# A change to a kernel

A Trainium2 kernel in Tile for eight cores. Each change is traced through the code before it is run; then its result is given, and at the end why.

## The reference

~~~python
import numpy as np
import jax
import jax.numpy as jnp
def _softmax(x, axis=-1):
    return jax.nn.softmax(x, axis=axis)
def _gelu(x):
    return jax.nn.gelu(x, approximate=True)
def _silu(x):
    return jax.nn.silu(x)
def _sigmoid(x):
    return jax.nn.sigmoid(x)
def _layernorm(x, axis=-1, eps=1e-05):
    m = jnp.mean(x, axis=axis, keepdims=True)
    v = jnp.var(x, axis=axis, keepdims=True)
    return (x - m) / jnp.sqrt(v + eps)
def _scatter_add(tgt, idx, src, axis=0):
    return tgt.at[idx].add(src)
def _segment_sum(src, seg, n):
    return jax.ops.segment_sum(src, seg, n)
kernel_name = 'mk_prb_d1_jaxref_r2_11a9bf'
def setup_float32(seed: int=0):
    np.random.seed(seed)
    _w = jnp.asarray
    def _L0_attn_setup():
        import jax, jax.numpy as jnp
        import numpy as np
        B, S, E = (2, 1024, 512)
        H, W_SIZE = (16, 128)
        D = E // H
        key = jax.random.key(0)
        ks = jax.random.split(key, 7)
        std = 1.0 / np.sqrt(E)
        return {'x': jax.random.normal(ks[0], (B, S, E), dtype=jnp.float32), 'Wq': jax.random.normal(ks[1], (E, E), dtype=jnp.float32) * std, 'bq': jax.random.normal(ks[2], (E,), dtype=jnp.float32) * std, 'Wk': jax.random.normal(ks[3], (E, E), dtype=jnp.float32) * std, 'bk': jax.random.normal(ks[4], (E,), dtype=jnp.float32) * std, 'Wv': jax.random.normal(ks[5], (E, E), dtype=jnp.float32) * std, 'bv': jax.random.normal(ks[6], (E,), dtype=jnp.float32) * std}
    _L0_attn_in = _L0_attn_setup()
    def _L0_ffn_setup():
        import math
        import jax, jax.numpy as jnp
        import numpy as np
        CAPACITY_FACTOR = 1.25
        key = jax.random.key(0)
        ks = jax.random.split(key, 5)
        B, S, H, F, E = (4, 2048, 512, 512, 32)
        scale_in = 1.0 / math.sqrt(H)
        scale_mid = 1.0 / math.sqrt(F)
        return {'x': jax.random.normal(ks[0], (B, S, H), dtype=jnp.float32), 'w_router': jax.random.normal(ks[1], (H, E), dtype=jnp.float32) * scale_in, 'w_gate': jax.random.normal(ks[2], (E, H, F), dtype=jnp.float32) * scale_in, 'w_up': jax.random.normal(ks[3], (E, H, F), dtype=jnp.float32) * scale_in, 'w_down': jax.random.normal(ks[4], (E, F, H), dtype=jnp.float32) * scale_mid}
    _L0_ffn_in = _L0_ffn_setup()
    _d = {'L0_attn_x': _L0_attn_in['x'], 'L0_attn_Wq': _L0_attn_in['Wq'], 'L0_attn_bq': _L0_attn_in['bq'], 'L0_attn_Wk': _L0_attn_in['Wk'], 'L0_attn_bk': _L0_attn_in['bk'], 'L0_attn_Wv': _L0_attn_in['Wv'], 'L0_attn_bv': _L0_attn_in['bv'], 'L0_ffn_w_router': _L0_ffn_in['w_router'], 'L0_ffn_w_gate': _L0_ffn_in['w_gate'], 'L0_ffn_w_up': _L0_ffn_in['w_up'], 'L0_ffn_w_down': _L0_ffn_in['w_down']}
    _x0 = _d['L0_attn_x']
    _d['L0_attn_x'] = jax.random.normal(jax.random.fold_in(jax.random.key(0), 1), (8, 1024, 512), dtype=_x0.dtype)
    del _x0
    return _d
def reference_float32(L0_attn_x, L0_attn_Wq, L0_attn_bq, L0_attn_Wk, L0_attn_bk, L0_attn_Wv, L0_attn_bv, L0_ffn_w_router, L0_ffn_w_gate, L0_ffn_w_up, L0_ffn_w_down):
    def _L0_attn_ref(x, Wq, bq, Wk, bk, Wv, bv):
        import jax, jax.numpy as jnp
        import numpy as np
        B, S, E = (2, 1024, 512)
        H, W_SIZE = (16, 128)
        D = E // H
        b, s, e = x.shape
        scale = jnp.float32(D) ** (-0.5)
        q = (x @ Wq.T + bq).reshape(b, H, s, D)
        k = (x @ Wk.T + bk).reshape(b, H, s, D)
        v = (x @ Wv.T + bv).reshape(b, H, s, D)
        i = jnp.arange(s)[:, None]
        j = jnp.arange(s)[None, :]
        mask = (j >= i - W_SIZE) & (j < i + W_SIZE)
        qk = jnp.einsum('bhid,bhjd->bhij', q, k)
        scores = jnp.where(mask, qk, 0.0) * scale
        probs = jax.nn.softmax(scores, axis=-1)
        out = jnp.einsum('bhij,bhjd->bhid', probs, v)
        out = out.transpose(0, 2, 1, 3).reshape(b, s, e)
        return out
    def _L0_ffn_ref(x, w_router, w_gate, w_up, w_down):
        import math
        import jax, jax.numpy as jnp
        import numpy as np
        CAPACITY_FACTOR = 1.25
        B, S, H = x.shape
        E = w_gate.shape[0]
        T = B * S
        C = int(math.ceil(CAPACITY_FACTOR * T / E))
        xt = x.reshape(T, H)
        logits = xt @ w_router
        probs = jax.nn.softmax(logits, axis=-1)
        top1 = jnp.argmax(probs, axis=-1)
        gate = jnp.take_along_axis(probs, top1[:, None], axis=1)[:, 0]
        onehot = jax.nn.one_hot(top1, E, dtype=jnp.int32)
        pos = jnp.cumsum(onehot, axis=0)[jnp.arange(T), top1] - 1
        accepted = pos < C
        slot = jnp.where(accepted, top1 * C + pos, E * C)
        buf = jnp.zeros((E * C + 1, H), dtype=x.dtype).at[slot].set(xt)
        buf = buf[:E * C].reshape(E, C, H)
        g = jnp.einsum('ech,ehf->ecf', buf, w_gate)
        u = jnp.einsum('ech,ehf->ecf', buf, w_up)
        y = jnp.einsum('ecf,efh->ech', jax.nn.silu(g) * u, w_down)
        out_tok = y.reshape(E * C, H)[jnp.clip(slot, 0, E * C - 1)]
        out_tok = jnp.where(accepted[:, None], out_tok * gate[:, None], 0.0)
        return (xt + out_tok).reshape(B, S, H)
    x = L0_attn_x
    xn = _layernorm(x, axis=-1)
    x = x + _L0_attn_ref(xn, L0_attn_Wq, L0_attn_bq, L0_attn_Wk, L0_attn_bk, L0_attn_Wv, L0_attn_bv) + _L0_ffn_ref(xn, L0_ffn_w_router, L0_ffn_w_gate, L0_ffn_w_up, L0_ffn_w_down)
    return x
_drawn_inputs = setup_float32
def setup_float32(seed=0):
    import zlib
    import numpy as np
    out = dict(_drawn_inputs(seed))
    spreads = {}
    factors = {'L0_attn_Wq': 2.833, 'L0_attn_bq': 8.0, 'L0_attn_bk': 8.0, 'L0_attn_bv': 8.0}
    for name, (base, spread) in spreads.items():
        noise = np.random.default_rng([zlib.crc32(name.encode()), seed]).standard_normal(out[name].shape)
        drawn = base * np.exp(spread * noise) if base else spread * noise
        out[name] = jnp.asarray(drawn.astype(out[name].dtype))
    for name, factor in factors.items():
        out[name] = (out[name] * factor).astype(out[name].dtype)
    return out
def setup_inputs():
    return {k: jnp.asarray(v).astype(jnp.bfloat16) for k, v in setup_float32(0).items()}
def reference(**inputs):
    out = reference_float32(**{k: v.astype(jnp.float32) for k, v in inputs.items()})
    return jax.tree.map(lambda v: v.astype(jnp.bfloat16), out)
~~~

## The kernel

This version passes the check below. Parts that the changes do not touch are left out, as marked.

~~~python
from contextlib import ExitStack
import concourse.bass as bass
import concourse.tile as tile
from concourse import mybir
from concourse.kernels.custom_comms.operand import get_peer_info
from concourse.libnrt import ArmIdentity
from concourse.masks import make_identity
BF = mybir.dt.bfloat16
F32 = mybir.dt.float32
I32 = mybir.dt.int32
U32 = mybir.dt.uint32
ALU = mybir.AluOpType
ACTF = mybir.ActivationFunctionType
AX = mybir.AxisListType
P = 128
NB = 8
E = 512
H = 16
D = 32
NE = 32
EL = 4
C = 320
CR = 321
G8 = [list(range(8))]
SCALE = float(D) ** -0.5
CORES = {}
# ... lines 27 to 29 left out
def input_shard_spec():
    shard = ("core_a", "core_b", "hbm")
    return {
        "L0_ffn_w_gate": (shard, None, None),
        "L0_ffn_w_up": (shard, None, None),
        "L0_ffn_w_down": (shard, None, None),
    }
def kernel(tc, ins, outs):
# ... lines 38 to 45 left out
    with ctx:
        const = ctx.enter_context(tc.tile_pool(name="const", bufs=1))
        big = ctx.enter_context(tc.tile_pool(name="big", bufs=1))
        work = ctx.enter_context(tc.tile_pool(name="work", bufs=2))
        ppool = ctx.enter_context(tc.tile_pool(name="pp", bufs=4))
        spsum = ctx.enter_context(tc.tile_pool(name="sps", bufs=2, space=bass.MemoryType.PSUM))
        mpsum = ctx.enter_context(tc.tile_pool(name="mps", bufs=4, space=bass.MemoryType.PSUM))
        def mm_tile(shape, dt=F32):
            return mpsum.tile(shape, dt, name="mm", tag="mm")
        man = ctx.enter_context(tc.manual_schedule(engines={mybir.EngineType.PE, mybir.EngineType.Activation,
                                                            mybir.EngineType.DVE, mybir.EngineType.Pool}))
        wr = const.tile([P, 4, NE], BF, name="wr")
        nc.scalar.dma_start(out=wr[:], in_=ins["L0_ffn_w_router"][:, :].rearrange("(t p) e -> p t e", p=P))
        xs = big.tile([P, NB, E], BF, name="xs")
# ... lines 60 to 64 left out
        wall = ppool.tile([P, 3, 4, E], BF, name="wall", tag="pt")
        for m, n in enumerate(("Wq", "Wk", "Wv")):
            nc.sync.dma_start(out=wall[:, m], in_=ins["L0_attn_" + n][:, :].rearrange("(t p) k -> p t k", p=P))
        braw = const.tile([16, 3, D], BF, name="braw")
        for m, n in enumerate(("bq", "bk", "bv")):
            nc.sync.dma_start(out=braw[:, m, :], in_=ins["L0_attn_" + n][:].rearrange("(c d) -> c d", d=D))
        arena = big.tile([P, 34816], BF, name="arena")
        wexp = arena[:, 0:24576].rearrange("p (e m t f) -> p e m t f", e=EL, m=3, t=4)
        xg = arena[:, 24576:29696].rearrange("p (g f) -> p g f", g=10)
        xgT = arena[:, 29696:34816].rearrange("p (t s) -> p t s", t=4)
# ... lines 75 to 81 left out
        def load_experts(which, behind):
            for el, k in which:
                n = ("w_gate", "w_up", "w_down")[k]
                d = nc.sync.dma_start(out=wexp[:, el, k], in_=ins["L0_ffn_" + n][el, :, :].rearrange("(t p) f -> p t f", p=P))
                if behind is None:
                    continue
                tc.add_manual_dep(d.ins, behind.ins.name, mybir.DependencyInfo(mybir.DependencyClass.Sync, mybir.DependencyReason.DATA),
                                  reason="leave the queues to more urgent transfers")
        load_experts([(0, 0), (0, 1)], None)
        ident = const.tile([P, P], BF, name="ident")
        make_identity(nc, ident[:])
        ones = const.tile([P, P], BF, name="ones")
        nc.vector.memset(ones[:], 1.0)
        warm = const.tile([P, 1], F32, name="warm")
        nc.vector.memset(warm[:], 0.0)
        nc.scalar.activation(out=warm[:], in_=warm[:], func=ACTF.Exp)
        desc32 = const.tile([P, NE], F32, name="desc32")
        nc.gpsimd.iota(desc32[:], pattern=[[-1, NE]], base=NE, channel_multiplier=0, allow_small_or_imprecise_dtypes=True)
        i8 = const.tile([P, 8], F32, name="i8")
        nc.gpsimd.iota(i8[:], pattern=[[1, 8]], base=0, channel_multiplier=0, allow_small_or_imprecise_dtypes=True)
        mhalf = const.tile([P, NB], F32, name="mhalf")
        nc.gpsimd.memset(mhalf[:], -0.5)
        tri = const.tile([P, P], BF, name="tri")
        nc.gpsimd.affine_select(out=tri[:], in_=ones[:], pattern=[[1, P]], compare_op=ALU.is_gt, fill=0.0,
                                base=0, channel_multiplier=-1)
        iotap = const.tile([P, 1], F32, name="iotap")
        nc.gpsimd.iota(iotap[:], pattern=[[0, 1]], base=0, channel_multiplier=1, allow_small_or_imprecise_dtypes=True)
        nc.gpsimd.iota(lo_ref, pattern=[[1, 64], [0, 64]], base=0, channel_multiplier=0, allow_small_or_imprecise_dtypes=True)
        descb = const.tile([P, NE], BF, name="descb")
        nc.vector.tensor_copy(descb[:], desc32[:])
        identf = const.tile([P, P], F32, name="identf")
        nc.vector.tensor_copy(identf[:], ident[:])
        myc = const.tile([P, EL], F32, name="myc")
        nc.vector.tensor_copy(myc[:], desc32[:, bass.ds(pid_v * EL, EL)])
        slot0 = const.tile([P, 1], F32, name="slot0")
        nc.vector.tensor_scalar(out=slot0[:], in0=myc[:, 0:1], scalar1=512.0, scalar2=None, op0=ALU.mult)
        before = const.tile([P, 8], F32, name="before")
        nc.vector.tensor_copy(before[:, 0:1], i8[:, bass.ds(pid_v, 1)])
        nc.vector.tensor_scalar(out=before[:], in0=i8[:], scalar1=before[:, 0:1], scalar2=None, op0=ALU.is_lt)
        for _ in range(7):
            idle = mm_tile([P, 4, P])
            nc.tensor.matmul(idle[:], lhsT=ones[:], rhs=ones[:].unsqueeze(1).to_broadcast([P, 4, P]), start=True, stop=True)
        csum = mm_tile([P, NE])
        for kt in range(4):
            nc.tensor.matmul(csum[:], lhsT=ones[:], rhs=wr[:, kt, :], start=(kt == 0), stop=(kt == 3))
        wc = const.tile([P, 4, NE], F32, name="wc")
        csb = const.tile([P, NE], F32, name="csb")
        nc.vector.tensor_scalar(out=csb[:], in0=csum[:], scalar1=-1.0 / E, scalar2=None, op0=ALU.mult)
        nc.vector.tensor_tensor(out=wc[:], in0=wr[:], in1=csb[:].unsqueeze(1).to_broadcast([P, 4, NE]), op=ALU.add)
        whi = const.tile([P, 4, NE], BF, name="whi")
        nc.vector.tensor_copy(whi[:], wc[:])
        wlo = const.tile([P, 4, NE], BF, name="wlo")
        nc.vector.tensor_tensor(out=wlo[:], in0=wc[:], in1=whi[:], op=ALU.subtract)
        xT = ppool.tile([P, 4, NB * P], BF, name="xT", tag="pt")
        logit = big.tile([P, NB, NE], F32, name="logit")
        mx = big.tile([P, NB], F32, name="mx")
        m2 = big.tile([P, NB], F32, name="m2")
        t0 = big.tile([P, NB, NE], BF, name="t0")
        oneh = big.tile([P, NB, NE], BF, name="oneh")
        xn = big.tile([P, NB, E], BF, name="xn", tag="xn")
        xnT = big.tile([P, 4, NB * P], BF, name="xnT")
        st = big.tile([P, NB, 6], F32, name="st")
        mv = big.tile([P, NB, 2], F32, name="mv")
        rs = big.tile([P, NB], F32, name="rs")
        def raw_transposes(blk):
            pt = mm_tile([P, 4, P], BF)
            for kt in range(4):
                nc.tensor.transpose(pt[:, kt, :], xs[:, blk, kt * P:(kt + 1) * P], ident[:])
            nc.scalar.copy(xT[:, :, blk * P:(blk + 1) * P], pt[:])
        lg = spsum.tile([P, NB, NE], F32, name="lg", tag="sp")
        def route(blk):
            for kt in range(4):
                for w in (whi, wlo):
                    nc.tensor.matmul(lg[:, blk, :], lhsT=xT[:, kt, blk * P:(blk + 1) * P], rhs=w[:, kt, :],
                                     start=(kt == 0 and w is whi), stop=(kt == 3 and w is wlo))
        def choose():
            nc.vector.tensor_reduce(out=mx[:], in_=lg[:], axis=AX.X, op=ALU.max)
            nc.vector.tensor_tensor(out=t0[:], in0=lg[:], in1=mx[:].unsqueeze(2).to_broadcast([P, NB, NE]), op=ALU.is_equal)
            nc.vector.tensor_tensor(out=t0[:], in0=t0[:], in1=descb[:].unsqueeze(1).to_broadcast([P, NB, NE]), op=ALU.mult)
            nc.vector.tensor_reduce(out=m2[:], in_=t0[:], axis=AX.X, op=ALU.max)
            nc.vector.tensor_tensor(out=oneh[:], in0=t0[:], in1=m2[:].unsqueeze(2).to_broadcast([P, NB, NE]), op=ALU.is_equal)
        def rstd(dst, var, n):
            nc.gpsimd.tensor_scalar(out=dst, in0=var, scalar1=1e-5, scalar2=None, op0=ALU.add)
            nc.gpsimd.tensor_tensor(out=dst, in0=dst, in1=mhalf[:, 0:n], op=ALU.pow)
        def normalise(b):
            nc.vector.tensor_scalar(out=xn[:, b, :], in0=xs[:, b, :], scalar1=mv[:, b, 0:1], scalar2=rs[:, b:b + 1],
                                    op0=ALU.subtract, op1=ALU.mult)
        def xn_transposes(b, eng):
            pt = mm_tile([P, 4, P], BF)
            for kt in range(4):
                nc.tensor.transpose(pt[:, kt, :], xn[:, b, kt * P:(kt + 1) * P], ident[:])
            eng(xnT[:, :, b * P:(b + 1) * P], pt[:])
        wT = ppool.tile([P, 3, 4, E], BF, name="wT", tag="pt")
        vT = ppool.tile([P, 4, NB * P], BF, name="vT", tag="pt")
        def w_transposes(m, kt, eng):
            pt = mm_tile([P, 4, P], BF)
            for et in range(4):
                nc.tensor.transpose(pt[:, et, :], wall[:, m, et, kt * P:(kt + 1) * P], ident[:])
            eng(wT[:, m, kt, :], pt[:].rearrange("p a b -> p (a b)"))
        act_copy, dve_copy = nc.scalar.copy, nc.vector.tensor_copy
        raw_transposes(0)
# ... lines 183 to 199 left out
        rstd(rs[:, 6:8], mv[:, 6:8, 1], 2)
        nc.gpsimd.iota(hi_ref, pattern=[[8, 4], [1, 5], [0, 64]], base=0, channel_multiplier=0, allow_small_or_imprecise_dtypes=True)
        nc.gpsimd.iota(c_ref, pattern=[[0, 20], [1, 64]], base=0, channel_multiplier=0, allow_small_or_imprecise_dtypes=True)
        w_transposes(0, 0, act_copy)
        w_transposes(0, 1, act_copy)
# ... lines 205 to 214 left out
        bias16 = const.tile([P, 3, 16], F32, name="bias16")
        brep = const.tile([16, 3, 4, D], BF, name="brep")
# ... lines 217 to 222 left out
        comb = const.tile([104, 2, 10], F32, name="comb")
# ... lines 224 to 228 left out
        qT = big.tile([P, 4, NB * P], BF, name="qT")
        kT = big.tile([P, 4, NB * P], BF, name="kT")
        xv = xnT[:].rearrange("p k (q j t) -> p k q j t", q=4, j=4)
        def project(m, dst, c0):
            dv = dst[:].rearrange("p q (t c) -> p c q t", c=16)
            pt = mm_tile([P, 2, 4, 64])
            for c2 in range(2):
                for kt in range(4):
                    for j in range(4):
                        nc.tensor.matmul(pt[32 * j:32 * j + 32, c2, :, :],
                                         lhsT=wT[:, m, kt, (c0 + c2) * D:(c0 + c2 + 1) * D],
                                         rhs=xv[:, kt, :, j, :], start=(kt == 0), stop=(kt == 3))
            for c2 in range(2):
                c = c0 + c2
                if m == 2 and c2:
                    nc.vector.tensor_scalar(out=dv[:, c], in0=pt[:, c2], scalar1=bias16[:, m, c:c + 1], scalar2=None, op0=ALU.add)
                else:
                    nc.scalar.activation(out=dv[:, c], in_=pt[:, c2], func=ACTF.Identity, bias=bias16[:, m, c:c + 1])
        units = [(0, qT, c0) for c0 in range(0, 16, 2)] + [(1, kT, c0) for c0 in range(0, 16, 2)] + [(2, vT, c0) for c0 in range(0, 16, 2)]
        def qk(n):
            for _ in range(n):
                if units:
                    project(*units.pop(0))
        choose()
        qk(1)
# ... lines 254 to 260 left out
        pay = big.tile([NB, P + NE], F32, name="pay")
        nc.vector.tensor_copy(pay[:, 0:P], ct[:])
        paid = nc.vector.tensor_copy(pay[:, P:P + NE], cn[:])
        rec = big.tile([NB, 8, P + NE], F32, name="rec")
# ... lines 265 to 273 left out
        selcol = const.tile([P, NB, 40], BF, name="selcol")
# ... lines 275 to 278 left out
        far8 = const.tile([40, 3, NB], F32, name="far8")
        far = const.tile([40, NB, P], BF, name="far")
        stk = const.tile([40, 2, 8 * (D + 1)], BF, name="stk")
        hi40 = const.tile([40, 2, 8 * (D + 1)], BF, name="hi40")
        v1 = big.tile([P, NB, H, D + 1], BF, name="v1")
        nc.gpsimd.memset(far8[:], 0.0)
        nc.gpsimd.memset(stk[:], 0.0)
        for r0 in (0, 32):
            nc.gpsimd.iota(far8[r0:r0 + 8, 0, :], pattern=[[1, NB]], base=0, channel_multiplier=-1, allow_small_or_imprecise_dtypes=True)
            fr = far8[r0:r0 + 8]
            nc.gpsimd.tensor_tensor(out=fr[:, 1], in0=fr[:, 0], in1=fr[:, 0], op=ALU.mult)
            nc.gpsimd.tensor_scalar(out=fr[:, 2], in0=fr[:, 1], scalar1=1.5, scalar2=None, op0=ALU.is_ge)
        nc.gpsimd.memset(v1[:, :, :, D:D + 1], 1.0)
        tks = big.tile([104, 64], F32, name="tks")
# ... lines 293 to 296 left out
        eqm = big.tile([P, 64, EL], BF, name="eqm")
        nc.vector.tensor_tensor(out=eqm[:], in0=cps[:].unsqueeze(2).to_broadcast([P, 64, EL]),
                                in1=myc[:].unsqueeze(1).to_broadcast([P, 64, EL]), op=ALU.is_equal)
        qk(1)
        tot = mm_tile([64, EL])
        for el in range(EL):
            nc.tensor.matmul(tot[:, el:el + 1], lhsT=eqm[:, :, el], rhs=ones[:, 0:1], start=True, stop=True)
        slb = big.tile([P, 64], F32, name="slb")
        nc.vector.tensor_scalar(out=slb[:], in0=cps[:], scalar1=-512.0, scalar2=slot0[:, 0:1], op0=ALU.mult, op1=ALU.add)
        totm = big.tile([64, 64, EL], BF, name="totm")
        nc.vector.tensor_tensor(out=totm[:], in0=tri[0:64, 0:64].unsqueeze(2).to_broadcast([64, 64, EL]),
                                in1=tot[:].unsqueeze(1).to_broadcast([64, 64, EL]), op=ALU.mult)
        qk(1)
        pos = mm_tile([P, 64, EL])
        nc.tensor.matmul(pos[:], lhsT=tri[:], rhs=eqm[:], start=True, stop=False)
        nc.tensor.matmul(pos[:], lhsT=ones[0:64, :], rhs=totm[:], start=False, stop=True)
        selp = big.tile([P, NB, NE], F32, name="selp")
        posm = selp[:].rearrange("p b (c e) -> p (b c) e", e=EL)
        nc.vector.scalar_tensor_tensor(out=posm, in0=pos[:], scalar=511.0, in1=eqm[:], op0=ALU.min, op1=ALU.mult)
        red = big.tile([P, 64], F32, name="red")
        nc.vector.tensor_reduce(out=red[:], in_=posm, axis=AX.X, op=ALU.add)
        sli = big.tile([P, 64], I32, name="sli")
        nc.vector.tensor_tensor(out=sli[:], in0=red[:], in1=slb[:], op=ALU.add)
        hii = big.tile([P, 64], I32, name="hii")
        nc.vector.tensor_scalar(out=hii[:], in0=sli[:], scalar1=6, scalar2=None, op0=ALU.logical_shift_right)
        hif = big.tile([P, 64], BF, name="hif")
# ... lines 323 to 327 left out
        loi = big.tile([P, 64], I32, name="loi")
        nc.vector.tensor_scalar(out=loi[:], in0=sli[:], scalar1=63, scalar2=None, op0=ALU.bitwise_and)
        lof = big.tile([P, 64], BF, name="lof")
# ... lines 331 to 346 left out
        for o in range(2):
            nc.tensor.matmul(ti[64 * o:64 * o + 64, :], lhsT=tks[:], rhs=comb[:, o, :], start=True, stop=True)
        idx = big.tile([P, 10], U32, name="idx")
        nc.vector.tensor_copy(idx[:], ti[:])
        onesf = const.tile([1, P], F32, name="onesf")
        nc.vector.memset(onesf[:], 1.0)
        cb = big.tile([1, 8, NE], F32, name="cb")
        cbs = big.tile([1, NE], F32, name="cbs")
        bmys = big.tile([P, 1, NE], F32, name="bmys")
        gpos = big.tile([P, NB], F32, name="gpos")
        yrow = big.tile([P, NB], U32, name="yrow")
        gs = big.tile([P, NB], F32, name="gs")
        gate = big.tile([P, NB], F32, name="gate")
        def result_rows():
            nc.vector.tensor_tensor(out=cb[:], in0=rec[0:1, :, P:P + NE], in1=before[0:1, :].unsqueeze(2).to_broadcast([1, 8, NE]), op=ALU.mult)
            nc.vector.tensor_reduce(out=cbs[:], in_=cb[:].rearrange("p c e -> p e c"), axis=AX.X, op=ALU.add)
            bmy = mm_tile([P, NE])
            nc.tensor.matmul(bmy[:], lhsT=onesf[:], rhs=cbs[:], start=True, stop=True)
            nc.vector.tensor_copy(bmys[:, 0], bmy[:])
            pc = mm_tile([P, NB, NE])
            for b in range(NB - 1):
                nc.tensor.matmul(pc[:, b + 1:NB, :], lhsT=ones[:],
                                 rhs=oneh[:, b:b + 1, :].to_broadcast([P, NB - 1 - b, NE]),
                                 start=(b == 0), stop=False, skip_group_check=True)
            nc.tensor.matmul(pc[:], lhsT=tri[:], rhs=oneh[:], start=False, stop=True, skip_group_check=True)
            nc.vector.tensor_tensor(out=selp[:], in0=pc[:], in1=bmys[:].to_broadcast([P, NB, NE]), op=ALU.add)
        def result_rows2():
            nc.vector.tensor_tensor(out=selp[:], in0=selp[:], in1=oneh[:], op=ALU.mult)
            nc.vector.tensor_reduce(out=gpos[:], in_=selp[:], axis=AX.X, op=ALU.add)
            nc.vector.tensor_scalar(out=gpos[:], in0=gpos[:], scalar1=float(C), scalar2=float(CR * NE), op0=ALU.min, op1=ALU.add)
            nc.vector.scalar_tensor_tensor(out=yrow[:], in0=m2[:], scalar=-float(CR), in1=gpos[:], op0=ALU.mult, op1=ALU.add)
            ex = selp
            nc.vector.tensor_tensor(out=ex[:], in0=logit[:], in1=mx[:].unsqueeze(2).to_broadcast([P, NB, NE]), op=ALU.subtract)
            nc.vector.tensor_tensor(out=ex[:], in0=ex[:], in1=rs[:].unsqueeze(2).to_broadcast([P, NB, NE]), op=ALU.mult)
            nc.scalar.activation(out=ex[:], in_=ex[:], func=ACTF.Exp)
            nc.vector.tensor_reduce(out=gs[:], in_=ex[:], axis=AX.X, op=ALU.add)
            nc.vector.reciprocal(gate[:], gs[:])
        stm = big.tile([P, 10, 6], F32, name="stm")
        mvm = big.tile([P, 10, 2], F32, name="mvm")
        rsm = big.tile([P, 10], F32, name="rsm")
        def gather(g0, g1):
            for g in range(g0, g1):
                last = nc.gpsimd.indirect_dma_start(out=xg[:, g, :], out_offset=None, in_=xflat,
                                                    in_offset=bass.IndirectOffsetOnAxis(ap=idx[:, g:g + 1], axis=0))
            return last
        def row_stats(g0, g1):
            for g in range(g0, g1):
                nc.vector.bn_stats(stm[:, g, :], xg[:, g, :])
                last = nc.vector.bn_aggr(mvm[:, g, :], stm[:, g, :])
            rstd(rsm[:, g0:g1], mvm[:, g0:g1, 1], g1 - g0)
            return last
        def row_norm(g0, g1):
            res = []
            for g in range(g0, g1):
                xq = work.tile([P, E], BF, name="xq", bufs=3)
                nc.vector.tensor_scalar(out=xq[:], in0=xg[:, g, :], scalar1=mvm[:, g, 0:1], scalar2=rsm[:, g:g + 1],
                                        op0=ALU.subtract, op1=ALU.mult)
                res.append((g, xq))
            return res
        def row_transposes(rows):
            for g, xq in rows:
                pt = mm_tile([P, 4, P], BF)
                for kt in range(4):
                    nc.tensor.transpose(pt[:, kt, :], xq[:, kt * P:(kt + 1) * P], ident[:])
                nc.vector.tensor_copy(xgT[:, :, g * P:(g + 1) * P], pt[:])
        rsum = logit[:, 0:4, :].rearrange("p a (b c d e) -> p (a b) c d e", b=2, c=2, e=1)
        base = xs
        pts = {}
        def p_tile(jb):
            if 2 <= jb < 5:
                return arena[:, (jb - 2) * 6144:(jb - 1) * 6144].rearrange("p (h i) -> p h i", h=H)
            t = ppool.tile([P, H, 3 * P], BF, name="pt", tag="pt")
            return t[:]
        def s_pair(jb, q):
            i0 = max(jb - 1, 0)
            n = (min(jb + 2, NB) - i0) * P
            if q == 0:
                pts[jb] = p_tile(jb)
            pt = pts[jb]
            sps = [spsum.tile([P, 2, 512], F32, name="sp", tag="sp") for _ in range(2)]
            for r in range(4):
                nc.tensor.matmul(sps[r // 2][:, r % 2, 0:n], lhsT=kT[r * D:(r + 1) * D, q, jb * P:(jb + 1) * P],
                                 rhs=qT[r * D:(r + 1) * D, q, i0 * P:i0 * P + n], start=True, stop=True)
            c0 = (i0 - jb + 1) * P
            for u in range(2):
                h = 4 * q + 2 * u
                nc.scalar.activation(out=pt[:, h:h + 2, c0:c0 + n], in_=sps[u][:, :, 0:n], func=ACTF.Exp, scale=SCALE)
            if q % 2:
                hs = slice(4 * q - 4, 4 * q + 4)
                if jb > 0:
                    nc.gpsimd.affine_select(out=pt[:, hs, 0:P], in_=pt[:, hs, 0:P], pattern=[[0, 8], [1, P]],
                                            compare_op=ALU.is_gt, fill=1.0, base=0, channel_multiplier=-1)
                if jb < NB - 1:
                    nc.gpsimd.affine_select(out=pt[:, hs, 2 * P:3 * P], in_=pt[:, hs, 2 * P:3 * P], pattern=[[0, 8], [-1, P]],
                                            compare_op=ALU.is_ge, fill=1.0, base=0, channel_multiplier=1)
        def pv(ib):
            at = work.tile([P, 2, 8, D], BF, name="at")
            for hh in range(2):
                po = mm_tile([P, 8, D + 1])
                nc.tensor.matmul(po[:], lhsT=far[:, ib, :], rhs=stk[:, hh, :], start=True, stop=False, skip_group_check=True)
                for hl in range(8):
                    h = hh * 8 + hl
                    for kb in range(max(ib - 1, 0), min(ib + 2, NB)):
                        cc0 = (ib - kb + 1) * P
                        nc.tensor.matmul(po[:, hl, :], lhsT=pts[kb][:, h, cc0:cc0 + P], rhs=v1[:, kb, h, :],
                                         start=False, stop=(hl == 7 and kb == min(ib + 1, NB - 1)), skip_group_check=True)
                ri = rsum[:, ib, hh]
                nc.vector.reciprocal(ri, po[:, :, D:D + 1])
                nc.vector.tensor_tensor(out=at[:, hh], in0=po[:, :, 0:D], in1=ri.to_broadcast([P, 8, D]), op=ALU.mult)
                if hh:
                    nc.vector.tensor_tensor(out=base[:, ib, :], in0=at[:].rearrange("p a h d -> p (a h d)"), in1=base[:, ib, :], op=ALU.add)
                if s_todo and (s_todo[0][0] < 7 or ib > 1):
                    s_some()
        s_todo = [(jb, q) for jb in range(NB) for q in range(4)]
        def s_some(n=1):
            for _ in range(n):
                if s_todo:
                    s_pair(*s_todo.pop(0))
        gather(0, 6)
        qk(1)
        w_transposes(2, 0, act_copy)
        result_rows()
        qk(1)
        w_transposes(2, 1, act_copy)
        row_stats(0, 3)
        later = gather(6, 10)
        qk(1)
        w_transposes(2, 2, act_copy)
        qk(1)
        w_transposes(2, 3, act_copy)
        load_experts([(2, 0), (2, 1), (2, 2), (3, 0), (3, 1), (3, 2)], later)
        ybuf = nc.dram_tensor("ybuf", [8, EL, CR, E], BF)
        rows = row_norm(0, 3)
        row_transposes(rows)
        while len(units) > 8:
            qk(1)
        result_rows2()
        row_stats(3, 5)
        def values():
            vs = [mm_tile([40, 8 * (D + 1)]) for _ in range(2)]
            for jb in range(NB + 1):
                if jb < NB:
                    pt = mm_tile([P, 4, P], BF)
                    for q in range(4):
                        nc.tensor.transpose(pt[:, q, :], vT[:, q, jb * P:(jb + 1) * P], ident[:])
                    nc.vector.tensor_copy(v1[:, jb, :, 0:D], pt[:].rearrange("p q (j d) -> p (q j) d", d=D))
                if jb > 0:
                    for hh in range(2):
                        nc.tensor.matmul(vs[hh][:], lhsT=selcol[:, jb - 1, :], rhs=v1[:, jb - 1, hh * 8:(hh + 1) * 8, :],
                                         start=(jb == 1), stop=(jb == NB))
                if jb % 3 == 1:
                    s_some()
            for hh in range(2):
                nc.vector.tensor_copy(hi40[:, hh, :], vs[hh][:])
                nc.vector.tensor_copy(stk[0:8, hh, :], hi40[0:8, hh, :])
                nc.vector.tensor_tensor(out=stk[32:40, hh, :], in0=vs[hh][32:40, :], in1=hi40[32:40, hh, :], op=ALU.subtract)
        def down(el, hv, dst, pieces, ys):
            with tc.collective(replica_groups=G8, shared_outs=[dst], sems=len(pieces), stream="y") as cc:
                for (ca, cb), sem in zip(pieces, cc.sems):
                    for c in range(ca, cb):
                        down_piece(el, c, hv, ys)
                    d = dst[:, :, ca * E:cb * E]
                    cc.remote_dma_broadcast_einops(d, ys[:, ca:cb].rearrange("p c h -> p (c h)"), remote_sem=sem,
                                                   repeat="R p f -> S R p f")
                    cc.wait_inc(sem, 16, acquire=[d])
        def down_piece(el, c, hv, ys):
            if True:
                py = mm_tile([P, E])
                for ft in range(4):
                    nc.tensor.matmul(py[0:107, :], lhsT=hv[:, ft, c, :], rhs=wexp[:, el, 2, ft, :], start=(ft == 0), stop=(ft == 3))
                if c == 0 or (c == 2 and el < EL - 1):
                    s_some()
                if c == 1:
                    nc.scalar.copy(ys[:, c, :], py[0:107, :])
                else:
                    nc.vector.tensor_copy(ys[:, c, :], py[0:107, :])
        for el in range(EL):
            hT = work.tile([P, 4, CR], BF, name="hT")
            nc.vector.memset(hT[:, :, C:CR], 0.0)
            for ft in range(4):
                pg = mm_tile([P, C])
                for kt in range(4):
                    nc.tensor.matmul(pg[:], lhsT=wexp[:, el, 0, kt, ft * P:(ft + 1) * P], rhs=xgT[:, kt, el * C:(el + 1) * C],
                                     start=(kt == 0), stop=(kt == 3))
                pu = mm_tile([P, C])
                for kt in range(4):
                    nc.tensor.matmul(pu[:], lhsT=wexp[:, el, 1, kt, ft * P:(ft + 1) * P], rhs=xgT[:, kt, el * C:(el + 1) * C],
                                     start=(kt == 0), stop=(kt == 3))
                th = work.tile([P, C], BF, name="th")
                nc.scalar.activation(out=th[:], in_=pg[:], func=ACTF.Tanh, scale=0.5)
                sg = work.tile([P, C], BF, name="sg")
                nc.vector.scalar_tensor_tensor(out=sg[:], in0=th[:], scalar=1.0, in1=pg[:], op0=ALU.add, op1=ALU.mult)
                nc.vector.scalar_tensor_tensor(out=hT[:, ft, 0:C], in0=sg[:], scalar=0.5, in1=pu[:], op0=ALU.mult, op1=ALU.mult)
                if ft < 2 or (ft == 2 and el in (1, 3)):
                    s_some()
                if el in (1, 2):
                    b = (el - 1) * 4 + ft
                    nc.gpsimd.tensor_tensor(out=xs[:, b, :], in0=xs[:, b, :], in1=xn[:, b, :], op=ALU.add)
                if ft == 3 and el == 1:
                    nc.gpsimd.tensor_copy(far[:], far8[:, 2, :].unsqueeze(2).to_broadcast([40, NB, P]))
                if ft == 1 and el < EL - 1:
                    rows = row_norm(*((3, 5), (5, 8), (8, 10))[el])
            if el < EL - 1:
                row_transposes(rows)
            qk((2, 3, 3, 0)[el])
            if el < 3:
                s_some()
            ys = work.tile([107, 3, E], BF, name="ys", bufs=1)
            hv = hT[:].rearrange("p t (m c) -> p t c m", c=3)
            dst = ybuf[:, el, :, :].rearrange("r (m c) h -> r m (c h)", c=3)
            pieces = ((0, 1), (1, 3)) if el == EL - 1 else ((0, 3),)
            down(el, hv, dst, pieces, ys)
            if el < 2:
                row_stats(*((5, 8), (8, 10))[el])
        yga = big.tile([P, 4, E], BF, name="yga")
        ygb = big.tile([P, 4, E], BF, name="ygb", tag="xn")
        def gather_results(ib):
            nc.gpsimd.indirect_dma_start(out=(yga if ib < 4 else ygb)[:, ib % 4, :], out_offset=None, in_=ybuf[:, :, :, :].rearrange("r e s h -> (r e s) h"),
                                         in_offset=bass.IndirectOffsetOnAxis(ap=yrow[:, ib:ib + 1], axis=0))
        def finish_tile(cc, s, ib):
            bs = base[:, ib, :]
            nc.vector.scalar_tensor_tensor(out=slots[ib][:, 0, :], in0=(yga if ib < 4 else ygb)[:, ib % 4, :], scalar=gate[:, ib:ib + 1], in1=bs,
                                           op0=ALU.mult, op1=ALU.add)
            send_tile(cc, s, ib, slots[ib][:, 0, :])
        def send_tile(cc, s, ib, bs, local=None):
# ... lines 572 to 580 left out
                        cc.wait_entry_barrier(synchronizes=[])
                    if local is not None:
                        nc.gpsimd.tensor_copy(local, bs)
                    n = sum(bin(get_peer_info(CORES[root + k], arm.pa).peer_dma_mask).count("1") for k in range(1, 8))
                    cc.wait_inc(s, n, acquire=[slots[ib][:, 1:8]])
            nc.sync.dma_start(out=out[:, ib * P:(ib + 1) * P, :].rearrange("b p e -> p b e"), in_=slots[ib])
        def pv_next(ib):
            while s_todo and s_todo[0][0] <= ib + 1:
                s_some()
            pv(ib)
        slots = [recv[:, 0], recv[:, 1], recv[:, 2], recv[:, 3], xnT[:].rearrange("p k (r f) -> p (k r) f", f=E),
                 pts[1].rearrange("p h i -> p (h i)")[:, 0:8 * E].rearrange("p (r f) -> p r f", f=E)]
        slots += [arena[:, k:k + 8 * E].rearrange("p (r f) -> p r f", f=E) for k in (0, 6144)]
        rounds = ((0, 5), (5, 3))
        qk(9)
        for ib0, n in rounds:
            with tc.collective(replica_groups=G8, shared_outs=slots[ib0:ib0 + n], sems=n, stream=("o", ib0), alternate_barrier_sems=True) as cc:
                if ib0 == 0:
                    values()
                    gather_results(0)
                    pv_next(0)
                    gather_results(1)
                for ib in range(ib0, ib0 + n):
                    finish_tile(cc, cc.sems[ib - ib0], ib)
                    if ib + 2 < NB:
                        gather_results(ib + 2)
                    if ib + 1 < NB:
                        pv_next(ib + 1)
        good = t0[:, 0:4, :].rearrange("p a b -> p (a b)")
        nc.vector.tensor_scalar(out=good, in0=logit[:, 0:4, :].rearrange("p a b -> p (a b)"), scalar1=1e-30, scalar2=None, op0=ALU.is_ge)
        gp = mm_tile([NB, NB * H])
        nc.tensor.matmul(gp[:], lhsT=ones[:, 0:NB], rhs=good, start=True, stop=True)
        gf = pay[:, 0:16]
        nc.vector.tensor_reduce(out=gf[:, 0:1], in_=gp[:], axis=AX.X, op=ALU.add)
        nc.vector.tensor_copy(gf[:, 1:16], gf[:, 0:1].to_broadcast([NB, 15]))
# ... lines 616 to 620 left out
        gm = const.tile([NB, 1], F32, name="gm")
        nc.vector.tensor_reduce(out=gm[:], in_=gr[:, :, 0], axis=AX.X, op=ALU.min)
        unsafe = const.tile([NB, 1], I32, name="unsafe")
        nc.vector.tensor_scalar(out=unsafe[:], in0=gm[:], scalar1=float(P * NB * H), scalar2=None, op0=ALU.is_lt)
        fb = ppool.tile([P, 3072], F32, name="fb", tag="pt")
        fo = ppool.tile([P, NB, E], BF, name="fo", tag="pt")
# ... lines 627 to 637 left out
        def exact_tile(ib):
            nc.sync.dma_start(out=xf, in_=x[bass.ds(pid_sp, 1), ib * P:(ib + 1) * P, :].rearrange("o p e -> p (o e)"))
            for hh in range(2):
                fp = mm_tile([P, 8, D + 1])
                nc.tensor.matmul(fp[:], lhsT=far[:, ib, :], rhs=stk[:, hh, :], start=True, stop=True)
                nc.vector.tensor_copy(fs[:, hh * 8:hh * 8 + 8, :], fp[:])
            j0, j1 = max(ib - 1, 0), min(ib + 2, NB)
            n = (j1 - j0) * P
            for h in range(H):
                q, r = divmod(h, 4)
                sp = mm_tile([P, 384])
                nc.tensor.matmul(sp[:, 0:n], lhsT=qT[r * D:(r + 1) * D, q, ib * P:(ib + 1) * P],
                                 rhs=kT[r * D:(r + 1) * D, q, j0 * P:j1 * P], start=True, stop=True)
                nc.vector.tensor_scalar(out=sv[:, 0:n], in0=sp[:, 0:n], scalar1=SCALE, scalar2=None, op0=ALU.mult)
                if ib > 0:
                    nc.gpsimd.affine_select(out=sv[:, 0:P], in_=sv[:, 0:P], pattern=[[1, P]], compare_op=ALU.is_ge, fill=0.0,
                                            base=0, channel_multiplier=-1)
                if ib < NB - 1:
                    nc.gpsimd.affine_select(out=sv[:, n - P:n], in_=sv[:, n - P:n], pattern=[[-1, P]], compare_op=ALU.is_gt, fill=0.0,
                                            base=0, channel_multiplier=1)
                nc.vector.tensor_reduce(out=nm, in_=sv[:, 0:n], axis=AX.X, op=ALU.max)
                nc.vector.tensor_scalar(out=nm, in0=nm, scalar1=0.0, scalar2=-1.0, op0=ALU.max, op1=ALU.mult)
                nc.scalar.activation(out=pb[:, 0:n], in_=sv[:, 0:n], func=ACTF.Exp, bias=nm)
                nc.scalar.activation(out=e0, in_=nm, func=ACTF.Exp)
# ... lines 662 to 664 left out
                nc.vector.tensor_copy(pT[:, 0:n], tp[:, 0:n])
                po = mm_tile([P, D + 1])
                for k in range(j1 - j0):
                    nc.tensor.matmul(po[:], lhsT=pT[:, k * P:(k + 1) * P], rhs=v1[:, j0 + k, h, :], start=(k == 0), stop=(k == j1 - j0 - 1))
                nc.vector.scalar_tensor_tensor(out=ov, in0=fs[:, h, :], scalar=e0, in1=po[:], op0=ALU.mult, op1=ALU.add)
                nc.vector.reciprocal(ov[:, D:D + 1], ov[:, D:D + 1])
                nc.vector.tensor_scalar(out=acc[:, h * D:(h + 1) * D], in0=ov[:, 0:D], scalar1=ov[:, D:D + 1], scalar2=None, op0=ALU.mult)
# ... lines 672 to 677 left out
        with tc.If(flag > 0):
            for ib0, n in rounds:
                with tc.collective(replica_groups=G8, shared_outs=slots[ib0:ib0 + n], sems=n, stream=("o", ib0), alternate_barrier_sems=True) as cc:
                    for ib in range(ib0, ib0 + n):
                        exact_tile(ib)
                        send_tile(cc, cc.sems[ib - ib0], ib, fo[:, ib, :], slots[ib][:, 0, :])
~~~

## The check

Each version is built for the chip and then run in the instruction-level simulator with its race detector on. The run must end, and the outputs must be finite and agree with the reference within bounds. A version can fail by a data race, a semaphore race, a deadlock, NaN or inf, wrong values, a read of memory that it has not written, or a refusal by the build. The simulator fills memory that was never written with NaN and refuses most reads of bytes that still belong to an earlier tile. Tile gives a tile its slot at its first write; tiles of one tag take their slots in the order in which the code first writes them, while other ready work may be reordered; a deadlock over slots is found when the kernel is built. The race detector takes semaphore waits and drains, with what follows from them, as order. Queue order serves between TensorE's matmuls and transposes, except in the row-tile case below; on another engine it does not order a compute instruction's write after an earlier compute instruction's read, whatever the distance. It also counts as data races, when nothing orders them, two engines on one PSUM bank and 32-partition quadrant, reads included; two matmuls from different row tiles of one tiling mode into one bank and quadrant; and two Pool instructions in which different Q7 cores both read or both write the same 16 partitions, the cores being counted from each operand's start partition. A wait on an engine's compute instruction covers its earlier compute instructions. Most reads of SBUF or PSUM bytes last written under another tensor's name are refused, padding included.

## Change 1, to the kernel above

~~~diff
--- before.py
+++ after.py
@@ -375,6 +375,7 @@
             nc.vector.tensor_reduce(out=gpos[:], in_=selp[:], axis=AX.X, op=ALU.add)
             nc.vector.tensor_scalar(out=gpos[:], in0=gpos[:], scalar1=float(C), scalar2=float(CR * NE), op0=ALU.min, op1=ALU.add)
             nc.vector.scalar_tensor_tensor(out=yrow[:], in0=m2[:], scalar=-float(CR), in1=gpos[:], op0=ALU.mult, op1=ALU.add)
+        def result_gates():
             ex = selp
             nc.vector.tensor_tensor(out=ex[:], in0=logit[:], in1=mx[:].unsqueeze(2).to_broadcast([P, NB, NE]), op=ALU.subtract)
             nc.vector.tensor_tensor(out=ex[:], in0=ex[:], in1=rs[:].unsqueeze(2).to_broadcast([P, NB, NE]), op=ALU.mult)
@@ -432,6 +433,12 @@
                 h = 4 * q + 2 * u
                 nc.scalar.activation(out=pt[:, h:h + 2, c0:c0 + n], in_=sps[u][:, :, 0:n], func=ACTF.Exp, scale=SCALE)
             if q % 2:
+                unmasked.append((jb, q))
+        unmasked = []
+        def mask_scores(upto=NB):
+            while unmasked and unmasked[0][0] <= upto:
+                jb, q = unmasked.pop(0)
+                pt = pts[jb]
                 hs = slice(4 * q - 4, 4 * q + 4)
                 if jb > 0:
                     nc.gpsimd.affine_select(out=pt[:, hs, 0:P], in_=pt[:, hs, 0:P], pattern=[[0, 8], [1, P]],
@@ -443,19 +450,19 @@
             at = work.tile([P, 2, 8, D], BF, name="at")
             for hh in range(2):
                 po = mm_tile([P, 8, D + 1])
-                nc.tensor.matmul(po[:], lhsT=far[:, ib, :], rhs=stk[:, hh, :], start=True, stop=False, skip_group_check=True)
                 for hl in range(8):
                     h = hh * 8 + hl
                     for kb in range(max(ib - 1, 0), min(ib + 2, NB)):
                         cc0 = (ib - kb + 1) * P
                         nc.tensor.matmul(po[:, hl, :], lhsT=pts[kb][:, h, cc0:cc0 + P], rhs=v1[:, kb, h, :],
-                                         start=False, stop=(hl == 7 and kb == min(ib + 1, NB - 1)), skip_group_check=True)
+                                         start=(hl == 0 and kb == max(ib - 1, 0)), stop=False, skip_group_check=True)
+                nc.tensor.matmul(po[:], lhsT=far[:, ib, :], rhs=stk[:, hh, :], start=False, stop=True, skip_group_check=True)
                 ri = rsum[:, ib, hh]
                 nc.vector.reciprocal(ri, po[:, :, D:D + 1])
                 nc.vector.tensor_tensor(out=at[:, hh], in0=po[:, :, 0:D], in1=ri.to_broadcast([P, 8, D]), op=ALU.mult)
                 if hh:
                     nc.vector.tensor_tensor(out=base[:, ib, :], in0=at[:].rearrange("p a h d -> p (a h d)"), in1=base[:, ib, :], op=ALU.add)
-                if s_todo and (s_todo[0][0] < 7 or ib > 1):
+                if ib > 0 and s_todo and (s_todo[0][0] < 7 or ib > 1):
                     s_some()
         s_todo = [(jb, q) for jb in range(NB) for q in range(4)]
         def s_some(n=1):
@@ -480,8 +487,6 @@
         row_transposes(rows)
         while len(units) > 8:
             qk(1)
-        result_rows2()
-        row_stats(3, 5)
         def values():
             vs = [mm_tile([40, 8 * (D + 1)]) for _ in range(2)]
             for jb in range(NB + 1):
@@ -494,7 +499,7 @@
                     for hh in range(2):
                         nc.tensor.matmul(vs[hh][:], lhsT=selcol[:, jb - 1, :], rhs=v1[:, jb - 1, hh * 8:(hh + 1) * 8, :],
                                          start=(jb == 1), stop=(jb == NB))
-                if jb % 3 == 1:
+                if jb in (1, 3, 5, 8) and s_todo[0][0] < 7 - (jb < 8):
                     s_some()
             for hh in range(2):
                 nc.vector.tensor_copy(hi40[:, hh, :], vs[hh][:])
@@ -514,7 +519,7 @@
                 py = mm_tile([P, E])
                 for ft in range(4):
                     nc.tensor.matmul(py[0:107, :], lhsT=hv[:, ft, c, :], rhs=wexp[:, el, 2, ft, :], start=(ft == 0), stop=(ft == 3))
-                if c == 0 or (c == 2 and el < EL - 1):
+                if c < 2 + (el in (0, 1, 3)):
                     s_some()
                 if c == 1:
                     nc.scalar.copy(ys[:, c, :], py[0:107, :])
@@ -537,27 +542,34 @@
                 sg = work.tile([P, C], BF, name="sg")
                 nc.vector.scalar_tensor_tensor(out=sg[:], in0=th[:], scalar=1.0, in1=pg[:], op0=ALU.add, op1=ALU.mult)
                 nc.vector.scalar_tensor_tensor(out=hT[:, ft, 0:C], in0=sg[:], scalar=0.5, in1=pu[:], op0=ALU.mult, op1=ALU.mult)
-                if ft < 2 or (ft == 2 and el in (1, 3)):
+                if ft < 2 or (ft == 2 and el == 0):
                     s_some()
+                mask_scores()
+                if el == 0 and ft == 0:
+                    row_stats(3, 5)
+                if el == 2 and ft == 3:
+                    result_rows2()
                 if el in (1, 2):
                     b = (el - 1) * 4 + ft
                     nc.gpsimd.tensor_tensor(out=xs[:, b, :], in0=xs[:, b, :], in1=xn[:, b, :], op=ALU.add)
                 if ft == 3 and el == 1:
                     nc.gpsimd.tensor_copy(far[:], far8[:, 2, :].unsqueeze(2).to_broadcast([40, NB, P]))
-                if ft == 1 and el < EL - 1:
+                if ft == 2 and el < EL - 1:
                     rows = row_norm(*((3, 5), (5, 8), (8, 10))[el])
             if el < EL - 1:
                 row_transposes(rows)
             qk((2, 3, 3, 0)[el])
-            if el < 3:
-                s_some()
+            s_some()
             ys = work.tile([107, 3, E], BF, name="ys", bufs=1)
             hv = hT[:].rearrange("p t (m c) -> p t c m", c=3)
             dst = ybuf[:, el, :, :].rearrange("r (m c) h -> r m (c h)", c=3)
             pieces = ((0, 1), (1, 3)) if el == EL - 1 else ((0, 3),)
             down(el, hv, dst, pieces, ys)
+            mask_scores()
             if el < 2:
                 row_stats(*((5, 8), (8, 10))[el])
+            elif el == 2:
+                result_gates()
         yga = big.tile([P, 4, E], BF, name="yga")
         ygb = big.tile([P, 4, E], BF, name="ygb", tag="xn")
         def gather_results(ib):
@@ -587,6 +599,7 @@
         def pv_next(ib):
             while s_todo and s_todo[0][0] <= ib + 1:
                 s_some()
+            mask_scores(ib + 1)
             pv(ib)
         slots = [recv[:, 0], recv[:, 1], recv[:, 2], recv[:, 3], xnT[:].rearrange("p k (r f) -> p (k r) f", f=E),
                  pts[1].rearrange("p h i -> p (h i)")[:, 0:8 * E].rearrange("p (r f) -> p r f", f=E)]
@@ -597,13 +610,13 @@
             with tc.collective(replica_groups=G8, shared_outs=slots[ib0:ib0 + n], sems=n, stream=("o", ib0), alternate_barrier_sems=True) as cc:
                 if ib0 == 0:
                     values()
+                    mask_scores(5)
                     gather_results(0)
                     pv_next(0)
-                    gather_results(1)
                 for ib in range(ib0, ib0 + n):
                     finish_tile(cc, cc.sems[ib - ib0], ib)
-                    if ib + 2 < NB:
-                        gather_results(ib + 2)
+                    for b in ((1, 2), (3, 4), (5, 6, 7), (), (), (), (), ())[ib]:
+                        gather_results(b)
                     if ib + 1 < NB:
                         pv_next(ib + 1)
         good = t0[:, 0:4, :].rearrange("p a b -> p (a b)")
~~~

### Trace

1. The diff, in its order.
- `result_rows2` is split. A new `result_gates` takes the softmax gate part (`selp` as `ex`, `logit`, `mx`, `rs`, `gs`, `gate`).
- `s_pair` stops masking. It appends (jb, q) to `unmasked`, and `mask_scores(upto)` later runs the Pool selects on `pts[jb]`.
- `pv`: the `far`/`stk` matmul goes from first to last in bank `po`, `start` moves to the first block matmul, and the `s_some` guard gains `ib > 0`.
- The calls `result_rows2()` and `row_stats(3, 5)` move into the expert loop.
- The `s_some` counts change in `values`, `down_piece` and the loop, which touches tags `sp` and `pt` and the arena.
- `mask_scores` calls are added, and `row_norm` moves from ft 1 to ft 2.
- `gather_results` calls are regrouped (`yga`, `ygb`, `yrow`).

2. Gate split. Could `selp` be overwritten between its uses? The printed writers are `posm`, `result_rows`, `result_rows2` and `ex`. After the change, `result_rows` runs before the loop, `result_rows2` at el 2 ft 3, and `result_gates` after el 2's `down`. That order is kept on DVE by the manual schedule, and Tile supplies the waits across engines. `rsum` aliases `logit[:, 0:4]`, but its first write is `nc.vector.reciprocal(ri, ...)` in `pv(0)`, after all experts. `good` overwrites `t0` only at the end. `yrow` is written before `gather_results(0)` and `gate` before `finish_tile(0)`. This closes.

3. Row statistics. `row_stats(3, 5)` now runs at el 0 ft 0, and `row_norm(3, 5)` at el 0 ft 2, so `mvm` and `rsm` precede their read. `xg` rows 3 and 4 come from `gather(0, 6)`. `row_stats(5, 8)` and `(8, 10)` follow the `down` of el 0 and el 1, before ft 2 of the next expert. `xq` has 3 buffers and at most three rows are held; `row_transposes(rows)` uses them after the ft loop, before the next `row_norm`. Columns of `xgT` for el 1 are 320..639, rows up to g = 4, transposed after el 0. Closed.

4. Score pairs in the arena. Does an early `s_some` overwrite weights still to be read? `pts[2..4]` cover the 6144 elements of experts 0..2. Numbering pairs n = 4*jb + q:
- el 0: ft 0,1,2 give 0,1,2; the tail gives 3; c = 0,1,2 give 4,5,6.
- el 1: ft 0,1 give 7,8; the tail 9; c = 0,1,2 give 10,11,12.
- el 2: ft 0,1 give 13,14; the tail 15; c = 0,1 give 16,17.
- el 3: ft 0,1 give 18,19; the tail 20; c = 0,1,2 give 21,22,23.
Pair 8 (jb 2) comes after all of expert 0. Pair 12 (jb 3, q 0) is issued inside el 1 at c = 2, but after `nc.tensor.matmul(py[0:107, :], ..., rhs=wexp[:, el, 2, ft, :]` of that last c, so no read of expert 1 follows in the code, and Tile orders the exp behind those reads.

5. Pairs 16 and 17 (jb 4) need more care: they write expert 2's area while c = 1 and c = 2 still have to read w_down. With 384 elements per head, q = 0 writes heads 0..3, elements 0..1535, and q = 1 writes heads 4..7, up to 3071. Gate and up weights fill 0..4095 and w_down 4096..6143. Gate and up of el 2 were last read in its ft loop, so w_down is intact. Pair 18 starts at element 3072 and runs to 4607, reaching w_down, but in el 3. The mask of (4, 1) covers heads 0..7 and runs after `down`. Closed by the element ranges.

6. Slots of tag `pt`, 4 buffers: `wall`, `xT`, `wT`, `vT`, then jb 0, 1, 5, 6, 7, and at the end `fb` and `fo`. `qk` takes 2 + 3 + 3 = 8 units, so the last read of `wT` is in el 2; jb 5 first writes at pair 20 in el 3. In `values`, `s_todo[0][0]` is 6: at jb 1, 3, 5 the test is 6 < 6, false; at jb 8 it is 6 < 7, so pair 24 takes `vT`'s slot. All eight groups of `vT` transposes have been issued by then, and nothing later reads `vT`. `s_todo[0]` exists on each test.
In `pv(0)` no pair runs. `pv(1)` gives 25, 26; `pv(2)` gives 27, 28. Pair 28 is jb 7 and takes jb 0's slot, whose last reader is `pv(1)`. `pv(3)` gives 29, 30 and `pv(4)` 31, all 32. No slot waits on later work of its own queues, so no cycle is seen. `spsum` still takes two tiles per pair, each freed by the exp just after it.

7. Deferred masks. Could `pv` read unmasked scores? During the experts, `mask_scores()` flushes everything after each ft and each `down`; pair 23 is flushed after el 3. Left over are (6, 1) from `pv(1)`, (6, 3) from `pv(2)`, (7, 1) from `pv(3)` and (7, 3) from `pv(4)`. `pv(5)` is the first reader of jb 6 and `pv_next(5)` calls `mask_scores(6)`. `pv(6)` first reads jb 7 and follows `mask_scores(7)`. The list is in jb order, so the head test skips none. `pts[jb]` still names the tile, and the masked columns 0:P and 2P:3P were written by exp under the same jb conditions. The Pool selects touch SBUF only.

8. `pv` accumulation. `po` is 8*33*4 = 1056 bytes, one bank. Does moving `start` lose sums? The first matmul (hl 0) has `start=True`; by the Trainium skill's PSUM page it clears the written-bits of the whole bank in the written quadrants, here all four, and keeps the data. For hl 0, later kb add. For hl 1..7 the first kb finds clear bits and overwrites, and the rest add. The final `far` matmul covers all 264 columns, whose bits are set, so it adds. All columns are written before DVE reads. Only one start opens the bank, so no other group is cleared. The K = 40 and K = 128 matmuls meet in this bank in the other order, but these tile heights are not two row tiles of one tiling mode. `far` and `stk` are written at el 1 and in `values`, before `pv(0)`.

9. Gathers. The tuple has 8 entries and covers 1..7 once; 0 comes before. Tile 1 is gathered at ib 0 before `finish_tile` 1, tile 4 at ib 1, tile 7 at ib 2. Each writes its own column of `yga` or `ygb`. `ygb` takes `xn`'s slot at gather 4; the Pool additions that read `xn` ended in el 2. Gather 1 now follows `finish_tile(0)` on Pool; `send_tile` is partly left out. A core's sending of tile 0 does not depend on gather 1, so this forms no circle between cores in the printed lines.

10. Slots of the second round. Slot 5 lies in `pts[1]`, last read by `pv(2)`; slots 6 and 7 lie in `pts[2]` and `pts[3]`, last read by `pv(3)` and `pv(4)`. All of these come in round one, and their masks earlier still. Round two's collective opens after `pv(5)`. Closed.

11. Weighing. No fault was met. The riskiest access is the exp of pairs 16 and 17 into expert 2's weights while w_down is still to be read; it closes because `pt[:, h:h + 2, c0:c0 + n]` stays in heads 0..7, below element 3072. Next come the bank-wide `start` in `pv`, closed by the written-bits, and pair 24 over `vT`, closed by the jb 8 test. What remains is the hidden part of `send_tile` around the moved gathers. The forecast is a pass.

Verdict before the run: it passes the check (chance of passing: 87 in 100).

### Result

The version passed the check.

## Why change 1 passed

A near version gave wrong values:

~~~text
AssertionError: relative error 2.149106e-01 > 2e-2
assert 0.2149105869520501 < 0.02
~~~

From that version to this one:

~~~diff
--- before.py
+++ after.py
@@ -456,5 +456,5 @@
                         cc0 = (ib - kb + 1) * P
                         nc.tensor.matmul(po[:, hl, :], lhsT=pts[kb][:, h, cc0:cc0 + P], rhs=v1[:, kb, h, :],
-                                         start=(kb == max(ib - 1, 0)), stop=False, skip_group_check=True)
+                                         start=(hl == 0 and kb == max(ib - 1, 0)), stop=False, skip_group_check=True)
                 nc.tensor.matmul(po[:], lhsT=far[:, ib, :], rhs=stk[:, hh, :], start=False, stop=True, skip_group_check=True)
                 ri = rsum[:, ib, hh]
~~~

The change moves the `far`/`stk` matmul in `pv` from first to last in bank `po`, so the group now opens with the block matmuls. The weak point is which matmul carries `start`. On trn2, by the Trainium skill's PSUM page, a start clears the written-bits of the whole 2 KiB bank in the quadrants written and keeps the data; a later matmul without it overwrites wherever the bit is clear. All eight heads of `po` (1056 bytes) share one bank. `start=(hl == 0 and kb == max(ib - 1, 0))` fires once. Heads 1 to 7 then find clear bits, overwrite on their first block and add after that, and the closing `far` matmul finds all 264 columns set and adds.

The near version has `start=(kb == max(ib - 1, 0))`, true once for each head. Each head's start clears the bits of the heads before it. After `hl` 7 only its 33 columns are set, so the closing matmul adds there and overwrites heads 0 to 6 with the far sum. That loses the block sums of 14 of the 16 heads. The far sums keep the reciprocal finite, so the check reports `relative error 2.149106e-01 > 2e-2` rather than NaN. In the kernel before the change, the `far` matmul came first with the only start and set the bits of all 264 columns, so every block matmul after it added.

The trace in hindsight. The forecast was right, and step 8 decided it: "Only one start opens the bank, so no other group is cleared" is the fact that separates the two versions. One detail is false: step 6 lists `vT` before jb 0, but a tile gets its slot at its first write, and pair 0 writes jb 0 at el 0 before `qk` first writes `vT`, so jb 0 takes the fourth slot; the step's conclusions hold, since `vT` is still read out before pair 24 and jb 0 before pair 28. The other recounts agree: pairs 0 to 23 fall in the expert loop and pair 24 in `values`; pairs 16 and 17 stop at element 3071, below `w_down` at 4096; the pairs masked last are (6, 1), (6, 3), (7, 1) and (7, 3). Step 9 rested partly on `send_tile`, which is partly left out; the pass settles its doubt about the regrouped gathers in the simulator only. Step 11 ranked the bank-wide start second, behind the arena writes.

To carry over. When a matmul covering all of a group's columns in a PSUM bank is moved to the end of that group, and the group's other matmuls write separate columns, check that `start` is set only on the group's first matmul issued in that bank and quadrant: a later start in the same quadrants clears the bits of columns already summed, and the closing matmul then overwrites them.
